# A change to a kernel

A Trainium2 kernel in Tile for eight cores. Each change is traced through the code before it is run; then its result is given, and at the end why.

## The inputs

From the reference program:

~~~python
kernel_name = 'mk_prb_d1_jaxref_r8_367c42'
_drawn_inputs = setup_float32
def setup_float32(seed: int=0):
    np.random.seed(seed)
    _w = jnp.asarray
    def _L0_attn_setup():
        import jax, jax.numpy as jnp
        import numpy as np
        EMBED_DIM = 128
        NUM_HEADS = 16
        D_K = EMBED_DIM // NUM_HEADS
        B, T = (4, 256)
        key = jax.random.key(0)
        k_x, k_wqkv, k_wo = jax.random.split(key, 3)
        x = jax.random.normal(k_x, (B, T, EMBED_DIM), dtype=jnp.float32)
        std = np.sqrt(2.0 / EMBED_DIM).astype(np.float32)
        W_qkv = jax.random.normal(k_wqkv, (EMBED_DIM, 3 * EMBED_DIM), dtype=jnp.float32) * std
        b_qkv = jnp.zeros((3 * EMBED_DIM,), dtype=jnp.float32)
        W_o = jax.random.normal(k_wo, (EMBED_DIM, EMBED_DIM), dtype=jnp.float32) * std
        b_o = jnp.zeros((EMBED_DIM,), dtype=jnp.float32)
        return {'x': x, 'W_qkv': W_qkv, 'b_qkv': b_qkv, 'W_o': W_o, 'b_o': b_o}
    _L0_attn_in = _L0_attn_setup()
    def _L0_ffn_setup():
        import jax, jax.numpy as jnp
        import numpy as np
        B, S, D, F, E, K = (2, 256, 128, 256, 8, 2)
        key = jax.random.key(0)
        ks = jax.random.split(key, 5)
        scale = 0.02
        return {'x': jax.random.normal(ks[0], (B, S, D), dtype=jnp.float32), 'Wg': jax.random.normal(ks[1], (E, D), dtype=jnp.float32) * scale, 'W1': jax.random.normal(ks[2], (E, F, D), dtype=jnp.float32) * scale, 'W2': jax.random.normal(ks[3], (E, F, D), dtype=jnp.float32) * scale, 'W3': jax.random.normal(ks[4], (E, D, F), dtype=jnp.float32) * scale}
    _L0_ffn_in = _L0_ffn_setup()
    _d = {'L0_attn_x': _L0_attn_in['x'], 'L0_attn_W_qkv': _L0_attn_in['W_qkv'], 'L0_attn_b_qkv': _L0_attn_in['b_qkv'], 'L0_attn_W_o': _L0_attn_in['W_o'], 'L0_attn_b_o': _L0_attn_in['b_o'], 'L0_ffn_Wg': _L0_ffn_in['Wg'], 'L0_ffn_W1': _L0_ffn_in['W1'], 'L0_ffn_W2': _L0_ffn_in['W2'], 'L0_ffn_W3': _L0_ffn_in['W3']}
    _x0 = _d['L0_attn_x']
    _d['L0_attn_x'] = jax.random.normal(jax.random.fold_in(jax.random.key(0), 1), (4, 512, 128), dtype=_x0.dtype)
    del _x0
    return _d
def setup_float32(seed=0):
    import zlib
    import numpy as np
    out = dict(_drawn_inputs(seed))
    spreads = {'L0_attn_b_qkv': (0.0, 0.1), 'L0_attn_b_o': (0.0, 0.345)}
    factors = {'L0_ffn_Wg': 8.0, 'L0_ffn_W1': 8.0, 'L0_ffn_W2': 8.0, 'L0_ffn_W3': 8.0}
    for name, (base, spread) in spreads.items():
        noise = np.random.default_rng([zlib.crc32(name.encode()), seed]).standard_normal(out[name].shape)
        drawn = base * np.exp(spread * noise) if base else spread * noise
        out[name] = jnp.asarray(drawn.astype(out[name].dtype))
    for name, factor in factors.items():
        out[name] = (out[name] * factor).astype(out[name].dtype)
    return out
def setup_inputs():
    return {k: jnp.asarray(v).astype(jnp.bfloat16) for k, v in setup_float32(0).items()}
~~~

## The kernel

This version passes the check below.

~~~python
import ml_dtypes
import numpy as np
import concourse.bass as bass
from concourse import mybir
from concourse.kernels.custom_comms.operand import get_peer_info
from concourse.libnrt import ArmIdentity, TRN2_NUM_CORES_PER_NODE
BF = mybir.dt.bfloat16
F32 = mybir.dt.float32
I32 = mybir.dt.int32
ACT = mybir.ActivationFunctionType
ALU = mybir.AluOpType
AX = mybir.AxisListType
ENG = mybir.EngineType
T, D, H, DK, E, F = 512, 128, 16, 8, 8, 256
NEG = -1.0e30
SCALE = float(DK) ** -0.5
SUM_LO, SUM_HI = 1.0e-18, 1.0e18
N_ARMS = 4 * TRN2_NUM_CORES_PER_NODE
def input_shard_spec():
    every = ("core_a", "core_b", "hbm")
    return {
        "L0_attn_x": (("core_a", "core_b"), None, None),
        "L0_ffn_W1": (every, None, None),
        "L0_ffn_W2": (every, None, None),
        "L0_ffn_W3": (every, None, None),
    }
def _chip(arm):
    first = int(arm) // 8 * 8
    cores = [ArmIdentity(k, n=N_ARMS) for k in range(first, first + 8)]
    return [c.pa for c in sorted(cores, key=lambda c: c.logical % 8)]
def _engines(src, dst):
    return get_peer_info(src, dst).peer_dma_mask.bit_count()
def _constants():
    ident = np.eye(128, dtype=np.float32)
    iota = np.tile(np.arange(8, dtype=np.float32), (128, 1))
    hmx = np.zeros((128, 8, 64), np.float32)
    hmx[np.arange(128), (np.arange(128) // DK) % 8, :] = 1.0
    c = np.arange(2)[:, None, None, None]
    k = np.arange(64)[None, :, None, None]
    p = np.arange(2)[None, None, :, None]
    i = np.arange(64)[None, None, None, :]
    keep = (2 * k + c <= 2 * i + p).astype(np.float32).reshape(128, 128)
    q = np.arange(128)[:, None, None, None, None]
    p = np.arange(2)[None, :, None, None, None]
    f = np.arange(2)[None, None, :, None, None]
    c = np.arange(2)[None, None, None, :, None]
    k = np.arange(64)[None, None, None, None, :]
    tri = np.where(128 * f + 2 * k + c > 2 * q + p, NEG, 0.0).astype(np.float32).reshape(128, 2, 256)
    cb = np.concatenate([ident, keep, iota], axis=1)
    return cb, hmx, tri
def kernel(tc, ins, outs):
    nc = tc.nc
    x = ins["L0_attn_x"]
    wqkv, bqkv = ins["L0_attn_W_qkv"], ins["L0_attn_b_qkv"]
    wo, bo = ins["L0_attn_W_o"], ins["L0_attn_b_o"]
    wg, w1, w2, w3 = ins["L0_ffn_Wg"], ins["L0_ffn_W1"], ins["L0_ffn_W2"], ins["L0_ffn_W3"]
    out = outs[0]
    cb_np, hmx_np, tri_np = _constants()
    cb_d = nc.inline_tensor(cb_np.astype(ml_dtypes.bfloat16), name="const_cb")
    hmx_d = nc.inline_tensor(hmx_np.astype(ml_dtypes.bfloat16), name="const_hm")
    tri_d = nc.inline_tensor(tri_np.astype(ml_dtypes.bfloat16), name="const_tri")
    with (
        tc.sbuf_pool(name="sb", bufs=1) as sb,
        tc.psum_pool(name="ps", bufs=2) as ps,
        tc.psum_pool(name="ms", bufs=3) as ms,
        tc.psum_pool(name="ps1", bufs=1) as ps1,
        nc.allow_low_precision(reason="bf16 operands"),
    ):
        order = tc.manual_schedule(engines={ENG.PE, ENG.DVE, ENG.Activation, ENG.Pool})
        order.__enter__()
        x_sb = sb.tile([128, 2, 2, D], BF, name="x_sb")
        nc.sync.dma_start(out=x_sb[:], in_=x[0].rearrange("(a q c) d -> q a c d", a=2, c=2))
        cbt = sb.tile([128, 264], BF, name="cbt")
        nc.sync.dma_start(out=cbt[:], in_=cb_d[:, :])
        ident, iota = cbt[:, 0:128], cbt[:, 256:264]
        keep2 = cbt[:, 128:256].rearrange("k (p i) -> k p i", p=2)
        wqkv_sb = sb.tile([128, 384], BF, name="wqkv_sb")
        nc.scalar.dma_start(out=wqkv_sb[:], in_=wqkv[:, :])
        bqv = sb.tile([128, 2], BF, name="bqv")
        nc.gpsimd.dma_start(out=bqv[:], in_=bqkv.rearrange("(s p) -> p s", s=3)[:, 0::2])
        hmx = sb.tile([128, 8, 64], BF, name="hmx")
        wg_sb = sb.tile([8, D], BF, name="wg_sb")
        nc.gpsimd.dma_start(out=wg_sb[:], in_=wg[:, :])
        wn = sb.tile([128, 3, 2, D], BF, name="wn")
        bo_sb = sb.tile([1, D], BF, name="bo_sb")
        wo_sb = sb.tile([128, D], BF, name="wo_sb")
        tri = sb.tile([128, 2, 256], BF, name="tri")
        nc.sync.dma_start(out=wn[:, 0], in_=w1[0].rearrange("(p s) d -> p s d", s=2))
        nc.sync.dma_start(out=wn[:, 1], in_=w2[0].rearrange("(p s) d -> p s d", s=2))
        nc.sync.dma_start(out=wn[:, 2].rearrange("d s f -> d (s f)"), in_=w3[0])
        nc.sync.dma_start(out=hmx[:], in_=hmx_d[:, :, :])
        nc.sync.dma_start(out=wo_sb[:], in_=wo[:, :])
        nc.sync.dma_start(out=bo_sb[:], in_=bo[:].rearrange("(o d) -> o d", o=1))
        nc.sync.dma_start(out=tri[:], in_=tri_d[:, :, :])
        nc.scalar.preload_act_table_set("natural_log_exp_and_others")
        zero = sb.tile([128, 512], BF, name="zero")
        nc.vector.memset(zero[:], 0.0)
        eps = sb.tile([128, 1], F32, name="eps")
        nc.vector.memset(eps[:], 1e-5)
        ones = sb.tile([128, 128], BF, name="ones")
        nc.vector.memset(ones[:], 1.0)
        pid = nc.vector.partition_id()
        par = nc.vector.snap(pid % 2, min_val=0, max_val=1)
        P = sb.tile([128, 4, H, 4, 64], BF, name="P")
        vaug = sb.tile([128, 4, H, DK + 1], BF, name="vaug")
        recv = sb.tile([128, 4, 2, 2, D], BF, name="recv")
        bq = sb.tile([128, 1], F32, name="bq")
        bv = sb.tile([128, 128], BF, name="bv")
        nc.gpsimd.memset(vaug[:, :, :, DK : DK + 1], 1.0)
        nc.gpsimd.memset(P[:, 1, :, 0, :], 0.0)
        nc.gpsimd.tensor_copy(bq[:], bqv[:, 0:1])
        nc.gpsimd.memset(P[:, 3, :, 2, :], 0.0)
        nc.gpsimd.tensor_copy(bv[:], bqv[:, 1:2].to_broadcast([128, 128]))
        bank = ps1.tile([128, 512], F32, name="bank")
        av = bank[:, 0:288].rearrange("p (a h d) -> p a h d", a=2, h=H)
        av0 = nc.tensor.matmul(
            bank[:], lhsT=zero[:, 0:128], rhs=zero[:], start=True, stop=False, skip_group_check=True,
        )
        def after(ins, first):
            tc.add_manual_dep(
                ins.ins, first.ins.name,
                mybir.DependencyInfo(mybir.DependencyClass.NoSync, mybir.DependencyReason.DATA),
                reason="psum group order",
            )
        def accumulate(dst, first, lhsT, rhs):
            m = nc.tensor.matmul(dst, lhsT=lhsT, rhs=rhs, start=False, stop=False, skip_group_check=True)
            after(m, first)
        def spin(n):
            for _ in range(n):
                accumulate(bank[:, 288:512], av0, zero[:, 0:128], zero[:, 0:224])
        spin(12)
        st = sb.tile([128, 4, 6], F32, name="st")
        mv = sb.tile([128, 2, 2, 2], F32, name="mv")
        lnv = sb.tile([128, 2, 2], F32, name="lnv")
        rstd = sb.tile([128, 2, 2], F32, name="rstd")
        xn = sb.tile([128, 2, 2, D], BF, name="xn")
        for a in range(2):
            for c in range(2):
                nc.vector.bn_stats(st[:, 2 * a + c, :], x_sb[:, a, c, :])
            for c in range(2):
                nc.vector.bn_aggr(mv[:, a, c, :], st[:, 2 * a + c, :])
            nc.scalar.activation(lnv[:, a, :], mv[:, a, :, 1], ACT.Ln, bias=eps[:])
            nc.scalar.activation(rstd[:, a, :], lnv[:, a, :], ACT.Exp, scale=-0.5)
        def apply_norm(a, c):
            nc.vector.tensor_scalar(
                xn[:, a, c, :], x_sb[:, a, c, :], mv[:, a, c, 0:1], rstd[:, a, c : c + 1],
                op0=ALU.subtract, op1=ALU.mult,
            )
        xT = sb.tile([128, 4, 128], BF, name="xT")
        xoT = sb.tile([128, 2, 128], BF, name="xoT")
        tps = [ms.tile([128, 2, 128], BF, name=f"tp{a}", tag="ms") for a in range(2)]
        qps = [ms.tile([128, 128], F32, name="q0", tag="ms"), None]
        kps = [ms.tile([128, 256], F32, name=f"k{a}", tag="ms") for a in range(2)]
        vps = ms.tile([128, 4, H, DK], F32, name="vps", tag="ms")
        qps[1] = ms.tile([128, 128], F32, name="q1", tag="ms")
        wps = ps.tile([128, 6, 128], BF, name="wps", tag="sc")
        rps = ps.tile([128, 5, 128], BF, name="rps", tag="sc")
        def flip_x(a):
            for c in range(2):
                nc.tensor.transpose(tps[a][:, c, :], xn[:, a, c, :], ident)
        def keep_x(a, copy):
            copy(
                xT[:, 2 * a : 2 * a + 2, :].rearrange("p f (c i) -> p f c i", c=2),
                tps[a][:].rearrange("p c (f i) -> p f c i", f=2),
            )
        def own_x(a):
            nc.vector.tensor_copy(
                xoT[:, a, :].rearrange("p (f i) -> p f i", f=2), xT[:, 2 * a : 2 * a + 2, bass.ds(par * 64, 64)]
            )
        KT = sb.tile([128, 512], BF, name="KT")
        qT = sb.tile([128, 256], BF, name="qT")
        QE = sb.tile([128, 8, 4, 64], BF, name="QE")
        def mm_k(a):
            nc.tensor.matmul(
                kps[a][:], lhsT=wqkv_sb[:, 128:256], rhs=xT[:, 2 * a : 2 * a + 2, :],
                start=True, stop=True,
            )
        def mm_q(a):
            nc.tensor.matmul(
                qps[a][:], lhsT=wqkv_sb[:, 0:128], rhs=xoT[:, a, :], start=True, stop=True
            )
        def keep_k(a):
            nc.scalar.copy(KT[:, 256 * a : 256 * a + 256], kps[a][:])
        def keep_q(a):
            nc.vector.tensor_scalar(
                qT[:, 128 * a : 128 * a + 128], qps[a][:], bq[:], None, op0=ALU.add
            )
        def expand_q(t):
            nc.vector.tensor_tensor(
                QE[:, :, t, :], qT[:, 64 * t : 64 * t + 64].unsqueeze(1).to_broadcast([128, 8, 64]), hmx[:],
                op=ALU.mult,
            )
        xo = sb.tile([128, 2, D], BF, name="xo")
        keep = sb.tile([128, 64], BF, name="keep")
        own = sb.tile([128, 2, 2], F32, name="own")
        def scores(j, t):
            s = ps.tile([128, 2, 8, 64], F32, name="s", tag="sc")
            for g in range(2):
                rows = slice(64 * g, 64 * g + 64)
                nc.tensor.matmul(
                    s[:, g, :, :], lhsT=KT[rows, 128 * j : 128 * j + 128], rhs=QE[rows, :, t, :], start=True, stop=True
                )
            nc.scalar.activation(P[:, j, :, t, :], s[:].rearrange("p g h i -> p (g h) i"), ACT.Exp, scale=SCALE)
            if j == t:
                eng = nc.gpsimd if j in (0, 2) else nc.vector
                eng.tensor_tensor(
                    P[:, j, :, t, :], P[:, j, :, t, :], keep[:].unsqueeze(1).to_broadcast([128, H, 64]), op=ALU.mult
                )
        def attend(a, j):
            for h in range(H):
                accumulate(
                    av[:, a, h, :], av0, P[:, j, h, 2 * a : 2 * a + 2, :].rearrange("p t i -> p (t i)"),
                    vaug[:, j, h, :],
                )
        rs = sb.tile([128, 2, H], F32, name="rs")
        at = sb.tile([128, 2, H, DK], BF, name="at")
        good = sb.tile([128, 2, H], BF, name="good")
        def normalize(a):
            nc.vector.reciprocal(rs[:, a, :], av[:, a, :, DK])
            nc.vector.tensor_tensor(
                at[:, a], av[:, a, :, 0:DK], rs[:, a, :].unsqueeze(2).to_broadcast([128, H, DK]), op=ALU.mult
            )
        atT = sb.tile([128, 2, 128], BF, name="atT")
        xr = sb.tile([128, 2, D], F32, name="xr")
        def project():
            atp = ms.tile([128, 2, 128], BF, name="atp", tag="ms")
            for a in range(2):
                nc.tensor.transpose(atp[:, a, :], at[:, a, :, :].rearrange("p h d -> p (h d)"), ident)
            nc.vector.tensor_copy(atT[:], atp[:])
            yo = ms.tile([128, 2, D], F32, name="yo", tag="ms")
            for a in range(2):
                nc.tensor.matmul(yo[:, a, :], lhsT=ones[0:1, :], rhs=bo_sb[:], start=True, stop=False)
                nc.tensor.matmul(yo[:, a, :], lhsT=bv[:], rhs=wo_sb[:], start=False, stop=False)
                nc.tensor.matmul(yo[:, a, :], lhsT=atT[:, a, :], rhs=wo_sb[:], start=False, stop=True)
            nc.vector.tensor_tensor(xr[:], yo[:], xo[:], op=ALU.add)
        rT = sb.tile([128, 5, 128], BF, name="rT")
        wgT = rT[:, 4, 0:8]
        gate = sb.tile([128, 2, 8], BF, name="gate")
        gsb = sb.tile([128, 3, 8], F32, name="gsb")
        sc = sb.tile([128, 2, 8], F32, name="sc")
        m8 = sb.tile([128, 2, 8], F32, name="m8")
        i8 = sb.tile([128, 2, 8], mybir.dt.uint32, name="i8")
        i8f = sb.tile([128, 2, 2], F32, name="i8f")
        dm = sb.tile([128, 2], F32, name="dm")
        e2 = sb.tile([128, 2], F32, name="e2")
        pr = sb.tile([128, 2, 2], F32, name="pr")
        pick = sb.tile([128, 2, 2, 8], F32, name="pick")
        def gating_scores():
            gps = ms.tile([128, 3, 2, 8], F32, name="gps", tag="ms")
            for a in range(2):
                for c in range(2):
                    nc.tensor.matmul(gps[:, a, c, :], lhsT=rT[:, 2 * a + c, :], rhs=wgT, start=True, stop=True)
            nc.tensor.matmul(gps[:, 2, 0, :], lhsT=ones[:], rhs=wgT, start=True, stop=True)
            return gps
        def gating_steps(gps):
            nc.vector.tensor_copy(gsb[:, 0:2, :].unsqueeze(2), gps[:, 0:2, bass.ds(par, 1), :])
            nc.vector.tensor_copy(gsb[:, 2, :], gps[:, 2, 0, :])
            yield
            nc.vector.tensor_tensor(
                sc[:], gsb[:, 2, :].unsqueeze(1).to_broadcast([128, 2, 8]),
                own[:, :, 0].unsqueeze(2).to_broadcast([128, 2, 8]), op=ALU.mult,
            )
            yield
            nc.vector.tensor_tensor(sc[:], gsb[:, 0:2, :], sc[:], op=ALU.subtract)
            yield
            for a in range(2):
                nc.vector.max(m8[:, a, :], sc[:, a, :])
            yield
            nc.vector.tensor_tensor(dm[:], m8[:, :, 1], m8[:, :, 0], op=ALU.subtract)
            for a in range(2):
                nc.vector.max_index(i8[:, a, :], m8[:, a, :], sc[:, a, :])
            yield
            nc.vector.tensor_tensor(dm[:], dm[:], own[:, :, 1], op=ALU.mult)
            nc.vector.tensor_copy(i8f[:], i8[:, :, 0:2])
            yield
        def gating_exp():
            nc.scalar.activation(e2[:], dm[:], ACT.Exp)
        def weight_steps():
            nc.vector.tensor_scalar(pr[:, :, 0], e2[:], 1.0, None, op0=ALU.add)
            nc.vector.tensor_tensor(
                pick[:], iota.unsqueeze(1).unsqueeze(1).to_broadcast([128, 2, 2, 8]),
                i8f[:].unsqueeze(3).to_broadcast([128, 2, 2, 8]), op=ALU.is_equal,
            )
            yield
            nc.vector.reciprocal(pr[:, :, 0], pr[:, :, 0])
            yield
            nc.vector.tensor_tensor(pr[:, :, 1], pr[:, :, 0], e2[:], op=ALU.mult)
            yield
            nc.vector.tensor_tensor(pick[:], pick[:], pr[:].unsqueeze(3).to_broadcast([128, 2, 2, 8]), op=ALU.mult)
            yield
            nc.vector.tensor_tensor(gate[:], pick[:, :, 0, :], pick[:, :, 1, :], op=ALU.add)
        xe = sb.tile([128, E, 2, 128], BF, name="xe")
        def gate_x(half):
            gb = ms.tile([128, 4, 2, 128], BF, name="gb", tag="ms")
            for n in range(4):
                for a in range(2):
                    e = 4 * half + n
                    nc.tensor.transpose(gb[:, n, a, :], gate[:, a, e : e + 1].to_broadcast([128, 128]), ident)
            nc.vector.tensor_tensor(
                xe[:, 4 * half : 4 * half + 4, :, :], gb[:], xoT[:].unsqueeze(1).to_broadcast([128, 4, 2, 128]),
                op=ALU.mult,
            )
        wt = sb.tile([128, 6, 128], BF, name="wt")
        wall = sb.tile([128, E, 6, 128], BF, name="wall")
        for a in range(2):
            for c in range(2):
                nc.tensor.transpose(rps[:, 2 * a + c, :], x_sb[:, a, c, :], ident)
        nc.tensor.transpose(rps[:, 4, 0:8], wg_sb[:], ident[0:8, 0:8])
        for m in range(3):
            for s in range(2):
                blk = wn[:, m].rearrange("d s f -> d (s f)")[:, s::2] if m == 2 else wn[:, m, s, :]
                nc.tensor.transpose(wps[:, 2 * m + s, :], blk, ident)
        apply_norm(0, 0)
        apply_norm(0, 1)
        flip_x(0)
        apply_norm(1, 0)
        apply_norm(1, 1)
        nc.scalar.copy(wt[:], wps[:])
        keep_x(0, nc.vector.tensor_copy)
        own_x(0)
        spin(2)
        flip_x(1)
        mm_k(0)
        mm_q(0)
        keep_k(0)
        keep_x(1, nc.vector.tensor_copy)
        nc.scalar.copy(rT[:, 0:2, :], rps[:, 0:2, :])
        mm_k(1)
        keep_k(1)
        keep_q(0)
        expand_q(0)
        nc.scalar.copy(rT[:, 2:4, :], rps[:, 2:4, :])
        nc.vector.tensor_copy(rT[:, 4, 0:8], rps[:, 4, 0:8])
        nc.vector.tensor_copy(keep[:].unsqueeze(1), keep2[:, bass.ds(par, 1), :])
        with tc.collective(replica_groups=[list(range(8))], shared_outs=[wall[:]], sems=1) as cc:
            (landed,) = cc.sems
            for arm in tc.SwitchCoreId([ENG.Pool], n=N_ARMS):
                rank = arm.logical % 8
                cores = _chip(arm)
                for k in range(8):
                    dst = (rank + k) % 8
                    peer = get_peer_info(arm.pa, cores[dst])
                    cc.remote_dma(
                        wall[:, rank], wt[:], remote_sem=landed, pid=peer.peer_pid,
                        routing_id=peer.peer_routing_id, dma_engine_mask=peer.peer_dma_mask,
                    )
                cc.wait_inc(landed, sum(_engines(c, arm.pa) for c in cores), acquire=[wall[:]])
        nc.gpsimd.memset(recv[:], 0.0)
        def mm_v(j):
            nc.tensor.matmul(vps[:, j, :, :], lhsT=xT[:, j, :], rhs=wqkv_sb[:, 256:384], start=True, stop=True)
        for j in range(4):
            mm_v(j)
        spin(2)
        scores(0, 0)
        expand_q(1)
        scores(1, 1)
        own_x(1)
        mm_q(1)
        gps = gating_scores()
        keep_q(1)
        expand_q(2)
        expand_q(3)
        scores(0, 1)
        nc.vector.tensor_copy(own[:, :, 0].unsqueeze(2), mv[:, :, bass.ds(par, 1), 0])
        nc.vector.tensor_copy(own[:, :, 1].unsqueeze(2), rstd[:, :, bass.ds(par, 1)])
        nc.vector.tensor_copy(vaug[:, :, :, 0:DK], vps[:])
        steps = gating_steps(gps)
        next(steps)
        nc.vector.tensor_copy(xo[:].unsqueeze(2), x_sb[:, :, bass.ds(par, 1), :])
        for _ in steps:
            pass
        scores(2, 2)
        attend(0, 1)
        gating_exp()
        scores(3, 3)
        attend(0, 0)
        for _ in weight_steps():
            pass
        scores(0, 2)
        gate_x(0)
        attend(1, 3)
        scores(0, 3)
        gate_x(1)
        normalize(0)
        scores(1, 2)
        attend(1, 0)
        scores(1, 3)
        def first(a, quad):
            h1 = ps.tile([128, 4, 2, 128], F32, name="h1", tag="sc")
            for n in range(4):
                for s in range(2):
                    nc.tensor.matmul(
                        h1[:, n, s, :], lhsT=wall[:, 4 * quad + n, s, :], rhs=xoT[:, a, :], start=True, stop=True
                    )
            return h1
        def silu(h1, lo, hi):
            sl = sb.tile([128, hi - lo, 2, 128], BF, name="sl", bufs=6)
            nc.scalar.activation(sl[:], h1[:, lo:hi], ACT.Silu)
            return sl
        def second(a, pair):
            h2 = ms.tile([128, 2, 2, 128], F32, name="h2", tag="ms")
            for n in range(2):
                for s in range(2):
                    e = 2 * pair + n
                    nc.tensor.matmul(
                        h2[:, n, s, :], lhsT=wall[:, e, 2 + s, :], rhs=xe[:, e, a, :], start=True, stop=True
                    )
            return h2
        def hidden(sl, h2):
            hid = sb.tile([128, 2, 2, 128], BF, name="hid", bufs=8)
            nc.vector.tensor_tensor(hid[:], sl, h2[:], op=ALU.mult)
            return hid
        def third(a, pair, hid):
            for n in range(2):
                for s in range(2):
                    accumulate(acc[:, a, :], acc0, hid[:, n, s, :], wall[:, 2 * pair + n, 4 + s, :])
        acc = ms.tile([128, 2, D], F32, name="acc", tag="ms")
        acc0 = nc.tensor.matmul(
            acc[:].rearrange("p a d -> p (a d)"), lhsT=zero[:, 0:128], rhs=zero[:, 0:256],
            start=True, stop=False, skip_group_check=True,
        )
        kept = {}
        def keep_second(a, pair):
            h2 = second(a, pair)
            kept[a, pair] = sb.tile([128, 2, 2, 128], BF, name=f"h2_{a}{pair}")
            nc.vector.tensor_copy(kept[a, pair][:], h2[:])
        keep_second(0, 0)
        scores(2, 3)
        attend(1, 1)
        nc.scalar.preload_act_table_set("silu_and_others")
        keep_second(0, 1)
        h00 = first(0, 0)
        attend(1, 2)
        normalize(1)
        nc.vector.tensor_scalar(good[:], av[:, :, :, DK], SUM_LO, None, op0=ALU.is_ge)
        nc.vector.scalar_tensor_tensor(good[:], av[:, :, :, DK], SUM_HI, good[:], op0=ALU.is_le, op1=ALU.mult)
        cnt = sb.tile([1, 1], I32, name="cnt")
        cntf = sb.tile([1, 1], F32, name="cntf")
        keep_second(0, 2)
        h01 = first(0, 1)
        cps = ms.tile([1, 32], F32, name="cps", tag="ms")
        nc.tensor.matmul(cps[:], lhsT=ones[:, 0:1], rhs=good[:].rearrange("p a h -> p (a h)"), start=True, stop=True)
        sl = {}
        sl[0, 0] = silu(h00, 0, 4)
        nc.vector.tensor_reduce(cntf[:], cps[:], axis=AX.X, op=ALU.add)
        keep_second(0, 3)
        nc.vector.tensor_copy(cnt[:], cntf[:])
        hid = {}
        hid[0, 0] = hidden(sl[0, 0][:, 0:2], kept[0, 0])
        hid[0, 1] = hidden(sl[0, 0][:, 2:4], kept[0, 1])
        h10 = first(1, 0)
        sl[0, 1] = silu(h01, 0, 4)
        third(0, 0, hid[0, 0])
        third(0, 1, hid[0, 1])
        project()
        h2 = {}
        h2[1, 0] = second(1, 0)
        hid[0, 2] = hidden(sl[0, 1][:, 0:2], kept[0, 2])
        hid[0, 3] = hidden(sl[0, 1][:, 2:4], kept[0, 3])
        h11 = first(1, 1)
        sl[1, 0] = silu(h10, 0, 4)
        third(0, 2, hid[0, 2])
        third(0, 3, hid[0, 3])
        h2[1, 1] = second(1, 1)
        hid[1, 0] = hidden(sl[1, 0][:, 0:2], h2[1, 0])
        hid[1, 1] = hidden(sl[1, 0][:, 2:4], h2[1, 1])
        h2[1, 2] = second(1, 2)
        third(1, 0, hid[1, 0])
        h2[1, 3] = second(1, 3)
        third(1, 1, hid[1, 1])
        sla = silu(h11, 0, 2)
        slb = silu(h11, 2, 4)
        hid[1, 2] = hidden(sla[:], h2[1, 2])
        third(1, 2, hid[1, 2])
        hid[1, 3] = hidden(slb[:], h2[1, 3])
        third(1, 3, hid[1, 3])
        order.__exit__(None, None, None)
        count = nc.values_load(
            cnt[0:1, 0:1], min_val=0, max_val=4096,
        )
        with tc.If(count < 2 * H * 128):
            with tc.For_i(0, 8, 1) as hh:
                qs = sb.tile([128, 256], BF, name="qs")
                nc.vector.tensor_copy(
                    qs[:].unsqueeze(1), QE[:, bass.ds(hh, 1), :, :].rearrange("p h t i -> p h (t i)")
                )
                for g in range(2):
                    rows = slice(64 * g, 64 * g + 64)
                    for a in range(2):
                        n = 2 * a + 2
                        sf = ps.tile([128, 2, 256], F32, name="sf", tag="sc")
                        nc.tensor.matmul(
                            sf[:, 0 : a + 1].rearrange("q a k -> q (a k)"),
                            lhsT=qs[rows, 128 * a : 128 * a + 128],
                            rhs=KT[rows, 0 : 256 * (a + 1)], start=True, stop=True,
                        )
                        sm = sb.tile([128, 2, 256], F32, name="sm", tag="sm")
                        if a:
                            nc.vector.tensor_copy(sm[:, 0, :], sf[:, 0, :])
                        nc.vector.tensor_tensor(
                            sm[:, a, :].unsqueeze(1), sf[:, a, :].unsqueeze(1),
                            tri[:, bass.ds(par, 1), :], op=ALU.add,
                        )
                        mx = sb.tile([128, 1], F32, name="mx", tag="mx")
                        nc.vector.tensor_reduce(
                            mx[:], sm[:, 0 : a + 1, :].rearrange("q a k -> q (a k)"), axis=AX.X, op=ALU.max
                        )
                        nc.vector.tensor_scalar(mx[:], mx[:], -SCALE, None, op0=ALU.mult)
                        pf = sb.tile([128, 512], BF, name="pf", tag="pf")
                        nc.scalar.activation(
                            pf[:, 0 : 256 * (a + 1)],
                            sm[:, 0 : a + 1, :].rearrange("q a k -> q (a k)"), ACT.Exp, scale=SCALE, bias=mx[:],
                        )
                        pt = ps.tile([128, 4, 128], BF, name="pt", tag="sc")
                        for j in range(n):
                            nc.tensor.transpose(pt[:, j, :], pf[:, 128 * j : 128 * j + 128], ident)
                        pts = sb.tile([128, 4, 128], BF, name="pts", tag="pts")
                        nc.vector.tensor_copy(pts[:, 0:n, :], pt[:, 0:n, :])
                        avf = ps.tile([128, DK + 1], F32, name="avf", tag="sc")
                        for j in range(n):
                            nc.tensor.matmul(
                                avf[:], lhsT=pts[:, j, :],
                                rhs=vaug[:, j, bass.ds(hh + 8 * g, 1), :].rearrange("p h d -> p (h d)"),
                                start=j == 0, stop=j == n - 1,
                            )
                        rf = sb.tile([128, 1], F32, name="rf", tag="rf")
                        nc.vector.reciprocal(rf[:], avf[:, DK : DK + 1])
                        nc.vector.tensor_scalar(
                            at[:, a, bass.ds(hh + 8 * g, 1), :].rearrange("p h d -> p (h d)"), avf[:, 0:DK], rf[:],
                            None, op0=ALU.mult,
                        )
            project()
        o = sb.tile([128, 2, D], BF, name="o")
        nc.vector.tensor_tensor(o[:], acc[:], xr[:], op=ALU.add)
        with tc.collective(
            replica_groups=[list(range(8))], shared_outs=[recv[:]], sems=1
        ) as cc:
            (arrived,) = cc.sems
            for arm in tc.SwitchCoreId([ENG.Pool], n=N_ARMS):
                rank = arm.logical % 8
                cores = _chip(arm)
                if rank:
                    peer = get_peer_info(arm.pa, cores[0])
                    for a in range(2):
                        cc.remote_dma(
                            recv[:, rank // 2, a, rank % 2, :], o[:, a, :], remote_sem=arrived,
                            pid=peer.peer_pid, routing_id=peer.peer_routing_id,
                            dma_engine_mask=peer.peer_dma_mask,
                        )
                else:
                    cc.wait_entry_barrier(synchronizes=[recv[:]])
                    cc.wait_inc(arrived, 2 * sum(_engines(c, arm.pa) for c in cores[1:]), acquire=[recv[:]])
        ov = out.rearrange("b (a q p) d -> q b a p d", a=2, p=2)
        nc.sync.dma_start(out=ov[:, 0, :, 0, :], in_=o[:])
        nc.scalar.dma_start(out=ov[:, 0, :, 1, :], in_=recv[:, 0, :, 1, :])
        nc.sync.dma_start(
            out=ov[:, 1:4].rearrange("q b a p d -> q (b a) (p d)"),
            in_=recv[:, 1:4].rearrange("q b a p d -> q (b a) (p d)"),
        )
~~~

## The check

Each version is built for the chip and then run in the instruction-level simulator with its race detector on. The run must end, and the outputs must be finite and agree with the reference within bounds. A version can fail by a data race, a semaphore race, a deadlock, NaN or inf, wrong values, a read of memory that it has not written, or a refusal by the build. The simulator fills memory that was never written with NaN and refuses most reads of bytes that still belong to an earlier tile. Tile gives a tile its slot at its first write; tiles of one tag take their slots in the order in which the code first writes them, while other ready work may be reordered; a deadlock over slots is found when the kernel is built.

## Change 1, to the kernel above

~~~diff
--- before.py
+++ after.py
@@ -106,11 +106,13 @@
         recv = sb.tile([128, 4, 2, 2, D], BF, name="recv")
         bq = sb.tile([128, 1], F32, name="bq")
         bv = sb.tile([128, 128], BF, name="bv")
+        KT = [sb.tile([128, 512], BF, name=f"KT{g}") for g in range(2)]
         nc.gpsimd.memset(vaug[:, :, :, DK : DK + 1], 1.0)
+        for g in range(2):
+            nc.gpsimd.memset(KT[g][64 - 64 * g : 128 - 64 * g, :], 0.0)
         nc.gpsimd.memset(P[:, 1, :, 0, :], 0.0)
         nc.gpsimd.tensor_copy(bq[:], bqv[:, 0:1])
-        nc.gpsimd.memset(P[:, 3, :, 2, :], 0.0)
-        nc.gpsimd.tensor_copy(bv[:], bqv[:, 1:2].to_broadcast([128, 128]))
+        nc.gpsimd.memset(recv[:], 0.0)
         bank = ps1.tile([128, 512], F32, name="bank")
         av = bank[:, 0:288].rearrange("p (a h d) -> p a h d", a=2, h=H)
         av0 = nc.tensor.matmul(
@@ -167,7 +169,6 @@
             nc.vector.tensor_copy(
                 xoT[:, a, :].rearrange("p (f i) -> p f i", f=2), xT[:, 2 * a : 2 * a + 2, bass.ds(par * 64, 64)]
             )
-        KT = sb.tile([128, 512], BF, name="KT")
         qT = sb.tile([128, 256], BF, name="qT")
         QE = sb.tile([128, 8, 4, 64], BF, name="QE")
         def mm_k(a):
@@ -180,7 +181,9 @@
                 qps[a][:], lhsT=wqkv_sb[:, 0:128], rhs=xoT[:, a, :], start=True, stop=True
             )
         def keep_k(a):
-            nc.scalar.copy(KT[:, 256 * a : 256 * a + 256], kps[a][:])
+            for g in range(2):
+                rows = slice(64 * g, 64 * g + 64)
+                nc.scalar.copy(KT[g][rows, 256 * a : 256 * a + 256], kps[a][rows, :])
         def keep_q(a):
             nc.vector.tensor_scalar(
                 qT[:, 128 * a : 128 * a + 128], qps[a][:], bq[:], None, op0=ALU.add
@@ -196,16 +199,14 @@
         def scores(j, t):
             s = ps.tile([128, 2, 8, 64], F32, name="s", tag="sc")
             for g in range(2):
-                rows = slice(64 * g, 64 * g + 64)
                 nc.tensor.matmul(
-                    s[:, g, :, :], lhsT=KT[rows, 128 * j : 128 * j + 128], rhs=QE[rows, :, t, :], start=True, stop=True
+                    s[:, g, :, :], lhsT=KT[g][:, 128 * j : 128 * j + 128], rhs=QE[:, :, t, :], start=True, stop=True
                 )
             nc.scalar.activation(P[:, j, :, t, :], s[:].rearrange("p g h i -> p (g h) i"), ACT.Exp, scale=SCALE)
-            if j == t:
-                eng = nc.gpsimd if j in (0, 2) else nc.vector
-                eng.tensor_tensor(
-                    P[:, j, :, t, :], P[:, j, :, t, :], keep[:].unsqueeze(1).to_broadcast([128, H, 64]), op=ALU.mult
-                )
+        def mask(j):
+            nc.vector.tensor_tensor(
+                P[:, j, :, j, :], P[:, j, :, j, :], keep[:].unsqueeze(1).to_broadcast([128, H, 64]), op=ALU.mult
+            )
         def attend(a, j):
             for h in range(H):
                 accumulate(
@@ -222,11 +223,12 @@
             )
         atT = sb.tile([128, 2, 128], BF, name="atT")
         xr = sb.tile([128, 2, D], F32, name="xr")
-        def project():
+        def turn():
             atp = ms.tile([128, 2, 128], BF, name="atp", tag="ms")
             for a in range(2):
                 nc.tensor.transpose(atp[:, a, :], at[:, a, :, :].rearrange("p h d -> p (h d)"), ident)
             nc.vector.tensor_copy(atT[:], atp[:])
+        def project():
             yo = ms.tile([128, 2, D], F32, name="yo", tag="ms")
             for a in range(2):
                 nc.tensor.matmul(yo[:, a, :], lhsT=ones[0:1, :], rhs=bo_sb[:], start=True, stop=False)
@@ -302,36 +304,38 @@
             )
         wt = sb.tile([128, 6, 128], BF, name="wt")
         wall = sb.tile([128, E, 6, 128], BF, name="wall")
+        def flip_w(m):
+            for s in range(2):
+                blk = wn[:, m].rearrange("d s f -> d (s f)")[:, s::2] if m == 2 else wn[:, m, s, :]
+                nc.tensor.transpose(wps[:, 2 * m + s, :], blk, ident)
         for a in range(2):
             for c in range(2):
                 nc.tensor.transpose(rps[:, 2 * a + c, :], x_sb[:, a, c, :], ident)
         nc.tensor.transpose(rps[:, 4, 0:8], wg_sb[:], ident[0:8, 0:8])
-        for m in range(3):
-            for s in range(2):
-                blk = wn[:, m].rearrange("d s f -> d (s f)")[:, s::2] if m == 2 else wn[:, m, s, :]
-                nc.tensor.transpose(wps[:, 2 * m + s, :], blk, ident)
+        flip_w(0)
+        flip_w(1)
         apply_norm(0, 0)
         apply_norm(0, 1)
         flip_x(0)
         apply_norm(1, 0)
         apply_norm(1, 1)
-        nc.scalar.copy(wt[:], wps[:])
+        nc.scalar.copy(wt[:, 0:4], wps[:, 0:4])
+        flip_w(2)
         keep_x(0, nc.vector.tensor_copy)
+        flip_x(1)
+        nc.scalar.copy(wt[:, 4:6], wps[:, 4:6])
+        nc.vector.tensor_copy(keep[:].unsqueeze(1), keep2[:, bass.ds(par, 1), :])
         own_x(0)
-        spin(2)
-        flip_x(1)
         mm_k(0)
         mm_q(0)
         keep_k(0)
         keep_x(1, nc.vector.tensor_copy)
-        nc.scalar.copy(rT[:, 0:2, :], rps[:, 0:2, :])
+        spin(2)
         mm_k(1)
         keep_k(1)
         keep_q(0)
+        nc.vector.tensor_copy(own[:, :, 0].unsqueeze(2), mv[:, :, bass.ds(par, 1), 0])
         expand_q(0)
-        nc.scalar.copy(rT[:, 2:4, :], rps[:, 2:4, :])
-        nc.vector.tensor_copy(rT[:, 4, 0:8], rps[:, 4, 0:8])
-        nc.vector.tensor_copy(keep[:].unsqueeze(1), keep2[:, bass.ds(par, 1), :])
         with tc.collective(replica_groups=[list(range(8))], shared_outs=[wall[:]], sems=1) as cc:
             (landed,) = cc.sems
             for arm in tc.SwitchCoreId([ENG.Pool], n=N_ARMS):
@@ -345,45 +349,56 @@
                         routing_id=peer.peer_routing_id, dma_engine_mask=peer.peer_dma_mask,
                     )
                 cc.wait_inc(landed, sum(_engines(c, arm.pa) for c in cores), acquire=[wall[:]])
-        nc.gpsimd.memset(recv[:], 0.0)
+        nc.gpsimd.memset(P[:, 3, :, 2, :], 0.0)
+        nc.gpsimd.tensor_copy(bv[:], bqv[:, 1:2].to_broadcast([128, 128]))
         def mm_v(j):
             nc.tensor.matmul(vps[:, j, :, :], lhsT=xT[:, j, :], rhs=wqkv_sb[:, 256:384], start=True, stop=True)
         for j in range(4):
             mm_v(j)
-        spin(2)
+        spin(1)
         scores(0, 0)
         expand_q(1)
-        scores(1, 1)
         own_x(1)
         mm_q(1)
+        scores(1, 1)
+        nc.vector.tensor_copy(rT[:], rps[:])
         gps = gating_scores()
         keep_q(1)
+        nc.vector.tensor_copy(own[:, :, 1].unsqueeze(2), rstd[:, :, bass.ds(par, 1)])
         expand_q(2)
+        scores(0, 1)
         expand_q(3)
-        scores(0, 1)
-        nc.vector.tensor_copy(own[:, :, 0].unsqueeze(2), mv[:, :, bass.ds(par, 1), 0])
-        nc.vector.tensor_copy(own[:, :, 1].unsqueeze(2), rstd[:, :, bass.ds(par, 1)])
+        steps = gating_steps(gps)
+        next(steps)
         nc.vector.tensor_copy(vaug[:, :, :, 0:DK], vps[:])
-        steps = gating_steps(gps)
-        next(steps)
+        next(steps)
+        scores(2, 2)
         nc.vector.tensor_copy(xo[:].unsqueeze(2), x_sb[:, :, bass.ds(par, 1), :])
+        next(steps)
+        mask(0)
+        next(steps)
+        scores(3, 3)
+        attend(0, 0)
+        mask(1)
+        next(steps)
+        next(steps)
+        gating_exp()
+        attend(0, 1)
+        scores(0, 2)
+        mask(2)
+        steps = weight_steps()
+        next(steps)
+        mask(3)
+        next(steps)
+        scores(0, 3)
+        normalize(0)
         for _ in steps:
             pass
-        scores(2, 2)
-        attend(0, 1)
-        gating_exp()
-        scores(3, 3)
-        attend(0, 0)
-        for _ in weight_steps():
-            pass
-        scores(0, 2)
+        attend(1, 3)
         gate_x(0)
-        attend(1, 3)
-        scores(0, 3)
-        gate_x(1)
-        normalize(0)
         scores(1, 2)
         attend(1, 0)
+        gate_x(1)
         scores(1, 3)
         def first(a, quad):
             h1 = ps.tile([128, 4, 2, 128], F32, name="h1", tag="sc")
@@ -414,59 +429,59 @@
             for n in range(2):
                 for s in range(2):
                     accumulate(acc[:, a, :], acc0, hid[:, n, s, :], wall[:, 2 * pair + n, 4 + s, :])
-        acc = ms.tile([128, 2, D], F32, name="acc", tag="ms")
-        acc0 = nc.tensor.matmul(
-            acc[:].rearrange("p a d -> p (a d)"), lhsT=zero[:, 0:128], rhs=zero[:, 0:256],
-            start=True, stop=False, skip_group_check=True,
-        )
         kept = {}
         def keep_second(a, pair):
             h2 = second(a, pair)
             kept[a, pair] = sb.tile([128, 2, 2, 128], BF, name=f"h2_{a}{pair}")
             nc.vector.tensor_copy(kept[a, pair][:], h2[:])
         keep_second(0, 0)
+        keep_second(0, 1)
         scores(2, 3)
+        nc.scalar.preload_act_table_set("silu_and_others")
         attend(1, 1)
-        nc.scalar.preload_act_table_set("silu_and_others")
-        keep_second(0, 1)
+        keep_second(0, 2)
         h00 = first(0, 0)
         attend(1, 2)
+        keep_second(0, 3)
+        h01 = first(0, 1)
         normalize(1)
         nc.vector.tensor_scalar(good[:], av[:, :, :, DK], SUM_LO, None, op0=ALU.is_ge)
         nc.vector.scalar_tensor_tensor(good[:], av[:, :, :, DK], SUM_HI, good[:], op0=ALU.is_le, op1=ALU.mult)
         cnt = sb.tile([1, 1], I32, name="cnt")
         cntf = sb.tile([1, 1], F32, name="cntf")
-        keep_second(0, 2)
-        h01 = first(0, 1)
+        sl, hid = {}, {}
+        sl[0, 0] = silu(h00, 0, 4)
+        keep_second(1, 0)
+        turn()
         cps = ms.tile([1, 32], F32, name="cps", tag="ms")
         nc.tensor.matmul(cps[:], lhsT=ones[:, 0:1], rhs=good[:].rearrange("p a h -> p (a h)"), start=True, stop=True)
-        sl = {}
-        sl[0, 0] = silu(h00, 0, 4)
         nc.vector.tensor_reduce(cntf[:], cps[:], axis=AX.X, op=ALU.add)
-        keep_second(0, 3)
-        nc.vector.tensor_copy(cnt[:], cntf[:])
-        hid = {}
         hid[0, 0] = hidden(sl[0, 0][:, 0:2], kept[0, 0])
         hid[0, 1] = hidden(sl[0, 0][:, 2:4], kept[0, 1])
+        nc.vector.tensor_copy(cnt[:], cntf[:])
         h10 = first(1, 0)
         sl[0, 1] = silu(h01, 0, 4)
+        project()
+        acc = ms.tile([128, 2, D], F32, name="acc", tag="ms")
+        acc0 = nc.tensor.matmul(
+            acc[:].rearrange("p a d -> p (a d)"), lhsT=zero[:, 0:128], rhs=zero[:, 0:256],
+            start=True, stop=False, skip_group_check=True,
+        )
+        h2 = {}
+        h2[1, 1] = second(1, 1)
+        h2[1, 2] = second(1, 2)
         third(0, 0, hid[0, 0])
         third(0, 1, hid[0, 1])
-        project()
-        h2 = {}
-        h2[1, 0] = second(1, 0)
         hid[0, 2] = hidden(sl[0, 1][:, 0:2], kept[0, 2])
         hid[0, 3] = hidden(sl[0, 1][:, 2:4], kept[0, 3])
         h11 = first(1, 1)
         sl[1, 0] = silu(h10, 0, 4)
         third(0, 2, hid[0, 2])
         third(0, 3, hid[0, 3])
-        h2[1, 1] = second(1, 1)
-        hid[1, 0] = hidden(sl[1, 0][:, 0:2], h2[1, 0])
+        hid[1, 0] = hidden(sl[1, 0][:, 0:2], kept[1, 0])
         hid[1, 1] = hidden(sl[1, 0][:, 2:4], h2[1, 1])
-        h2[1, 2] = second(1, 2)
+        h2[1, 3] = second(1, 3)
         third(1, 0, hid[1, 0])
-        h2[1, 3] = second(1, 3)
         third(1, 1, hid[1, 1])
         sla = silu(h11, 0, 2)
         slb = silu(h11, 2, 4)
@@ -492,7 +507,7 @@
                         nc.tensor.matmul(
                             sf[:, 0 : a + 1].rearrange("q a k -> q (a k)"),
                             lhsT=qs[rows, 128 * a : 128 * a + 128],
-                            rhs=KT[rows, 0 : 256 * (a + 1)], start=True, stop=True,
+                            rhs=KT[g][rows, 0 : 256 * (a + 1)], start=True, stop=True,
                         )
                         sm = sb.tile([128, 2, 256], F32, name="sm", tag="sm")
                         if a:
@@ -529,6 +544,7 @@
                             at[:, a, bass.ds(hh + 8 * g, 1), :].rearrange("p h d -> p (h d)"), avf[:, 0:DK], rf[:],
                             None, op0=ALU.mult,
                         )
+            turn()
             project()
         o = sb.tile([128, 2, D], BF, name="o")
         nc.vector.tensor_tensor(o[:], acc[:], xr[:], op=ALU.add)
~~~

### Trace

1. The diff, hunk by hunk.
 - `KT` becomes two [128, 512] tiles. Pool zeroes the opposite half of each, and `memset(recv)` moves ahead of the first collective.
 - The P[:,3,:,2] memset and the `bv` copy move behind that collective.
 - `keep_k` writes half rows into `KT[g]`. `scores` contracts all 128 rows.
 - The masks become `mask(j)` on DVE.
 - `project` is split into `turn` and `project`.
 - `flip_w(m)` splits the weight transposes, and the `wt` copy is made in two parts.
 - The three copies out of `rps` become `nc.vector.tensor_copy(rT[:], rps[:])`, placed after `scores(1, 1)`.
 - The gating, vaug, xo, mask and weight steps are interleaved.
 - The `acc` allocation moves after `project`, and the h2 tiles are reordered (tag "ms", 3 slots).
 - The fallback uses `KT[g]` and calls `turn()`.

2. KT. Pool memsets KT[0][64:128] and KT[1][0:64]. `keep_k(a)` fills KT[0][0:64] and KT[1][64:128] for columns 0:256 and 256:512. Every byte of both tiles is therefore written. Does the full contraction still give the right heads? For g=0, rows 64..127 of KT are zero, and QE there is finite (q times a 0/1 mask), so they add 0. For g=1, rows 64..127 with `hmx` selecting (p//8)%8 give heads 8..15. The sums equal the former half-row sums. The fallback reads KT[g][rows], the written half. Closed.

3. Pool order. `memset(P[:, 3, :, 2, :])` and `bv` now follow `cc.wait_inc(landed, ...)`. Can that wait depend on something needing them? The sends need `wt`, which comes from `flip_w(0..2)` and two ACT copies. None of these touches P or `bv`. `attend(1, 3)` and `project` read those bytes later. The recv memset is now earlier, still before the second collective and its `wait_entry_barrier(synchronizes=[recv[:]])`. No cycle.

4. wps. PE does flip_w(0), flip_w(1) and flip_x(0). ACT copies blocks 0:4, then PE flips m=2 into blocks 4:6 of the same bank. Is a bank shared between an ACT read and a PE write? Both are accesses to one tile by two engines, which Tile serializes. The transposes overwrite and do not accumulate, so clearing has_written bits harms nothing. `wt` is fully written by the two copies (0:4 and 4:6). Closed.

5. "sc" slots. `rps` and `wps` hold both. Its only reader, the `rT` copy, releases `rps` late. Could `scores(0, 0)` or `scores(1, 1)` wait for it in a cycle? The last DVE instructions before the copy are keep_q(0), the own mean, expand_q(0), expand_q(1) and own_x(1). They need k/q matmuls that stand before `scores(0, 0)` on PE, and no scores output. The copy itself needs only the first transposes. PE can wait for it without a cycle. Closed for deadlock.

6. The contents that this copy reads. `rps = ps.tile([128, 5, 128], BF, ...)`. Its writers are `nc.tensor.transpose(rps[:, 2 * a + c, :], ...)` for blocks 0, 1, 2, 3, all 128 columns, and `nc.tensor.transpose(rps[:, 4, 0:8], wg_sb[:], ident[0:8, 0:8])` for eight columns of block 4. `wg_sb` is [8, 128], so that transpose yields [128, 8].
 In bf16 the tile has 640 elements, 1280 bytes per partition. Elements 0..511 and 512..519 are written, and 520..639 (bytes 1040..1279) are not. The earlier code read exactly the written parts: `rps[:, 0:2, :]`, `rps[:, 2:4, :]` and `rps[:, 4, 0:8]`. The new line reads all 640.

7. Does anything else write bytes 1040..1279 first? `rps` is the first-written tile of tag "sc", so no earlier tile used its slot. The zeroing matmul `av0` writes `bank`, a different pool. The Trainium skill's PSUM page says that `first_mm` clears bits, not data, so no transpose supplies values for the rest of the bank. An even count of eight elements also means that transpose pairs do not spill past element 519. The 120 columns stay unwritten on all 128 partitions, and the copy reads them on every run.

8. Does it reach an output? `wgT = rT[:, 4, 0:8]` and `rT[:, 2 * a + c, :]` with 2a+c in 0..3 are the only later reads of `rT`. The NaN columns rT[:,4,8:128] are never used in gating, so the results would be right. The check nevertheless names a read of memory not written as a failure in itself, and this copy is such a read.

9. "ms" slots, first-write order: tp0, tp1, k0, q0, k1, vps, q1, gps, gb, gb, h2 for (0,0) to (0,3), h2(1,0), atp, cps, yo, acc, h2(1,1), h2(1,2), h2(1,3). After `acc`, which lives to the end, two slots remain. h2(1,1) and h2(1,2) take them. h2(1,3) waits for hid[1,1], coded before `second(1, 3)`, which needs silu(h10). PE issued h10 before, so there is no cycle. vps waits on tp/k/q releases by DVE and ACT that precede it. gps needs `rT`, and the vaug copy comes after the gps read on DVE, while gps gets the slot freed by `keep_k` or `keep_q`. Closed.

10. Generators and masks. `gating_steps` has six yields, and `next(steps)` is called six times before `gating_exp()`, so dm and i8f are complete. own[:,:,0] precedes trip 2 and own[:,:,1] precedes trip 6. `weight_steps` gets two calls and then the loop finishes, before `gate_x(0)`. mask(0) precedes attend(0, 0), mask(1) precedes attend(0, 1), mask(3) precedes attend(1, 3) and mask(2) precedes attend(1, 2). Each mask follows its exp. normalize(0) follows attend(0, 0) and attend(0, 1). Closed.

11. Tail. `normalize(1)` precedes `turn()`, `turn()` precedes `project()`, and `acc0` exists before the first `third`. kept[1,0] is written before hid[1,0]. In the fallback, `turn()` then `project()` rewrite atT and xr from the new `at`. Closed.

12. Weighing. Slots, masks, collectives and values hold. The one fault is certain on every schedule: the DVE copy of all of `rps` reads 120 PSUM columns per partition that nothing wrote. The read itself is met before any use of a value. The NaN that the simulator places there is copied into `rT` but reaches no output, so a wrong or NaN output is less likely than an objection to the read. The forecast is a read of unwritten memory. The remaining chance of passing is that the unused NaNs go unreported.

Verdict before the run: it reads memory that it has not written, or goes out of bounds (chance of passing: 14 in 100).

### Result

The version read memory that it had not written, or went out of bounds.

~~~text
concourse.bass_interp.WorkerFailure: Worker process crashed during simulation: 1 (exit code 1), 2 (exit code 1), 3 (exit code 1), 4 (exit code 1), 5 (exit code 1), 6 (exit code 1), 7 (exit code 1), 8 (exit code 1)
Worker 1 raised RuntimeError: Attempt to read data for psum tensor rps_193 (id: 10) accessed memory that's partially uninitialized
(The other workers' errors are in this exception's `raised`, and on stderr.)
~~~

## Trying a fix

Steps 6 and 7 found it. The message's psum tensor rps_193 is the tile `rps`, [128, 5, 128], and "partially uninitialized" is its elements 520 to 639, columns 8:128 of block 4, which `nc.vector.tensor_copy(rT[:], rps[:])` reads. A repair has to read only the written columns.

~~~diff
--- before.py
+++ after.py
@@ -362,5 +362,6 @@
         mm_q(1)
         scores(1, 1)
-        nc.vector.tensor_copy(rT[:], rps[:])
+        nc.vector.tensor_copy(rT[:, 0:4, :], rps[:, 0:4, :])
+        nc.vector.tensor_copy(rT[:, 4, 0:8], rps[:, 4, 0:8])
         gps = gating_scores()
         keep_q(1)
~~~

The two copies read blocks 0 to 3 and eight columns of block 4, all written by the transposes, and they fill all that `gating_scores` reads of `rT`. Both stay on DVE at the old place, so the release of `rps` still needs nothing later. No tile or slot is added. The remaining risk is a second fault that the crash hid, in the reordered "ms" tiles or the `KT` halves; the trace found none there. Chance of passing: 88 in 100.

The patched version passed the check.

The run confirms that the patched version passes the whole check; it was not run on a chip. The patch cures the fault: the 520 written elements are copied and nothing else. It gives up the single whole-tile copy, but keeps the copying on DVE after `scores(1, 1)`. "A repair has to read only the written columns" is too narrow: writing elements 520 to 639 before the copy would also remove the unwritten read.

## Why change 1 failed

The rule that decides the case is the check's own: a read, by a DVE copy, of memory that the version has not written fails, whether or not the value is used later. Before change 1, three copies covered exactly what the transposes had written, so the gap in block 4 was never touched.

On a chip the outputs would not suffer: the PSUM page of the Trainium skill says that data persists from whatever ran before, so the whole-tile copy would move whatever was left there into `rT[:, 4, 8:128]`, and the printed code reads only `rT[:, 2 * a + c, :]` and `rT[:, 4, 0:8]` afterwards. Only the checker objects; the failing version was not run on a chip.

The trace in hindsight. The forecast was right. Step 6 decided it, and its count holds; step 7 rightly excluded another writer of those bytes. Step 9's slot order matches the code. After `acc` two slots remain, held by h2(1,1) and h2(1,2); h2(1,1) is released by `hid[1, 1]`, which is coded before `second(1, 3)`, so its conclusion holds, and the patched version met no slot deadlock. Step 12's doubt whether the unused NaNs would go unreported is settled: the read itself is refused, so its sentence that the NaN is copied into `rT` is false for this run.

To carry over. When several partial copies out of a tile are merged into one whole-tile copy, count the elements written before it against the tile's full shape, even if later code never uses the remainder.
